# Two-layer transformer with attention, experts, delta-rule recurrence and cross-attention

A Trainium2 kernel in raw Bass, and a series of changes to it. Each change is traced through the code, then its result is given.

`program` builds one list of step functions per engine, and each engine of the block runs its own list in order. Activations for `B` = 4 batches stay in SBUF buffers such as `x_cur`, `x_aux` and `dev`, while matmul results pass through the eight PSUM banks of `ps`. The tensor engine projects, scores and transposes, the scalar engine applies exponentials and evacuates PSUM, the vector engine does norms, masks and sums, and GPSIMD helps with masking and products. Ordering between engines comes from named semaphores: a producer raises one with `then_inc`, a consumer waits for a count, and `link` makes the vector engine wait for its own instruction. Buffers with two or four slots are reused by batch, chunk or unit index, guarded by counts of earlier uses.

## The inputs

The reference program's inputs, by name, type and shape:

~~~text
x: float32 [4, 512, 128]
ctx_1024: float32 [4, 32, 128]
L0_attn_gate_w: float32 [128, 1, 7]
L0_attn_gate_b: float32 [128]
L0_attn_cand_w: float32 [128, 1, 7]
L0_attn_cand_b: float32 [128]
L0_attn_log_decay: float32 [128]
L0_attn_out_w: float32 [128, 128]
L0_attn_out_b: float32 [128]
L0_attn_norm_w: float32 [128]
L0_xattn_ln1_g: float32 [128]
L0_xattn_ln1_b: float32 [128]
L0_xattn_ln2_g: float32 [128]
L0_xattn_ln2_b: float32 [128]
L0_xattn_Wq: float32 [128, 1024]
L0_xattn_Wkv: float32 [128, 2048]
L0_xattn_Wo: float32 [1024, 128]
L0_ffn_Wq: float32 [128, 128]
L0_ffn_bq: float32 [128]
L0_ffn_Wk: float32 [128, 128]
L0_ffn_bk: float32 [128]
L0_ffn_Wv: float32 [128, 128]
L0_ffn_bv: float32 [128]
L0_ffn_Wo: float32 [128, 128]
L0_ffn_bo: float32 [128]
L0_ffn_router_w: float32 [128, 1]
L0_ffn_router_b: float32 [1]
L0_ffn_W1: float32 [4, 128, 512]
L0_ffn_b1: float32 [4, 512]
L0_ffn_W2: float32 [4, 512, 128]
L0_ffn_b2: float32 [4, 128]
L0_ffn_ln1_g: float32 [128]
L0_ffn_ln1_b: float32 [128]
L0_ffn_ln2_g: float32 [128]
L0_ffn_ln2_b: float32 [128]
L1_attn_norm1_w: float32 [128]
L1_attn_norm2_w: float32 [128]
L1_attn_conv_w: float32 [128, 4]
L1_attn_conv_b: float32 [128]
L1_attn_wq: float32 [128, 128]
L1_attn_wk: float32 [128, 128]
L1_attn_wv: float32 [128, 128]
L1_attn_wb: float32 [128, 16]
L1_attn_wa: float32 [128, 16]
L1_attn_wo: float32 [128, 128]
L1_attn_wg: float32 [128, 345]
L1_attn_wu: float32 [128, 345]
L1_attn_wd: float32 [345, 128]
L1_xattn_Wq: float32 [128, 128]
L1_xattn_bq: float32 [128]
L1_xattn_Wk: float32 [128, 128]
L1_xattn_bk: float32 [128]
L1_xattn_Wv: float32 [128, 128]
L1_xattn_bv: float32 [128]
L1_xattn_Wo: float32 [128, 128]
L1_xattn_bo: float32 [128]
L1_ffn_ln1_w: float32 [128]
L1_ffn_ln2_w: float32 [128]
L1_ffn_wqkv: float32 [192, 128]
L1_ffn_wo: float32 [128, 128]
L1_ffn_gate_w: float32 [8, 128]
L1_ffn_w13: float32 [8, 512, 128]
L1_ffn_w2: float32 [8, 128, 256]
~~~

## The kernel

This version passes the check below. Parts that the changes do not touch are left out, as marked.

~~~python
from contextlib import ExitStack
import numpy as np
import concourse.bass as bass
from concourse import mybir
ALU = mybir.AluOpType
ACT = mybir.ActivationFunctionType
AX = mybir.AxisListType
F32 = mybir.dt.float32
I32 = mybir.dt.int32
B, T, D = 4, 512, 128
H, HD = 16, 8
XH, XD = 16, 64
S = 32
KEYS = T + S
QB = T // 128
UNITS = H * QB
E0, C0 = 4, 4
E1, C1 = 8, 2
FI, FC = 345, 3
FW = FI // FC
TAPS, CTAPS = 7, 4
CH = 64
NCH = T // CH
NEG = -1.0e30
B7 = 25
VEC = {}
# ... lines 27 to 33 left out
NVEC = sum(w for _, w in VEC.values())
GROUPS = {
# ... lines 36 to 46 left out
def program(nc, xT, ctxT, vecs, groups, out, stages=6):
    ctx = ExitStack()
    with ctx:
        def sb(name, cols, dt=F32):
            return ctx.enter_context(nc.sbuf_tensor(name, [128, cols], dt))
        sem_of = {}
        def sem(name):
            if name not in sem_of:
                sem_of[name] = ctx.enter_context(nc.semaphore(name))
            return sem_of[name]
# ... lines 57 to 78 left out
        ps = ctx.enter_context(nc.psum_tensor("ps", [128, 8, 512], F32))
        def v(name, i=0, n=1):
            c = VEC[name][0] + i
            return vec[:, c:c + n]
        class Carve:
            def __init__(self):
                self.at = 0
# ... lines 86 to 91 left out
        class Norm:
            count = 0
            def __init__(self, chunks, ready, gain=None, bias=None, eps="eps5", mean=True):
                self.chunks, self.ready, self.gain, self.bias, self.eps, self.mean = chunks, ready, gain, bias, eps, mean
                self.first = Norm.count
                Norm.count += len(chunks)
            def tmp(self, buf, n):
                _, _, w, slot = self.chunks[n]
                return buf[:, slot, 0:w]
# ... lines 101 to 113 left out
            def act(self, e):
# ... lines 115 to 127 left out
                for n, (src, _, w, slot) in enumerate(self.chunks):
                    e.wait_ge(sem("norm_ln"), self.first + n + 1)
                    e.activation(self.tmp(dev, n), self.tmp(dev, n), ACT.Exp, scale=-0.5).then_inc(sem("norm_dev"), 1)
            def dve(self, e):
                if self.mean:
                    for n, (src, _, w, slot) in enumerate(self.chunks):
                        e.wait_ge(sem("norm_mean"), self.first_mean + n + 1)
                        e.tensor_tensor(self.tmp(cent, n), src, ps[:, slot, 0:w],
                                        ALU.subtract).then_inc(sem("norm_cent"), 1)
                for n, (src, dst, w, slot) in enumerate(self.chunks):
                    c = self.tmp(cent, n) if self.mean else src
                    e.wait_ge(sem("norm_dev"), self.first + n + 1)
                    if self.mean:
                        e.wait_ge(sem("norm_cent"), self.first_mean + n + 1)
                    if self.gain is None:
                        e.tensor_tensor(dst, c, self.tmp(dev, n), ALU.mult).then_inc(sem("norm_done"), 1)
                    elif self.bias is None:
                        e.scalar_tensor_tensor(out=dst, in0=c, scalar=v(self.gain), in1=self.tmp(dev, n),
                                               op0=ALU.mult, op1=ALU.mult).then_inc(sem("norm_done"), 1)
                    else:
                        e.scalar_tensor_tensor(out=self.tmp(cent, n), in0=c, scalar=v(self.gain),
                                               in1=self.tmp(dev, n), op0=ALU.mult,
                                               op1=ALU.mult).then_inc(sem("norm_scaled"), 1)
                        e.wait_ge(sem("norm_scaled"), self.scaled + n + 1)
                        e.tensor_scalar(dst, self.tmp(cent, n), v(self.bias), None,
                                        ALU.add).then_inc(sem("norm_done"), 1)
            def done(self, n):
                return sem("norm_done"), self.first + n + 1
# ... lines 156 to 164 left out
        def batches(src, dst):
            return [(src[:, b, :], dst[:, b, :], T, b) for b in range(B)]
        def counted(name, base=0, step=1):
            return [(sem(name), base + step * (b + 1)) for b in range(B)]
        pe_steps, act_steps, dve_steps, pool_steps, sp_steps = [], [], [], [], []
        final = None
        def add_norm(n):
            pe_steps.append(n.pe)
            act_steps.append(n.act)
            dve_steps.append(n.dve)
        link_count = [0]
        def link(e, ins):
            link_count[0] += 1
            ins.then_inc(sem("dve_link"), 1)
            e.wait_ge(sem("dve_link"), link_count[0])
# ... lines 180 to 184 left out
        P = TAPS // 2
# ... lines 186 to 192 left out
        def load_x(e):
            e.dma_start(vec[:, :], vecs).then_inc(sem("load_vec"), 16)
            e.dma_start(x_cur[:, :, :], xT).then_inc(sem("load_x"), 16)
            e.dma_start(x_pad[:, :, P:P + T], xT).then_inc(sem("load_x"), 16)
            e.dma_start(ctx_in[:, :], ctxT).then_inc(sem("load_ctx"), 16)
        sp_steps += [load_x, load_first]
        def b1_dve(e):
# ... lines 200 to 230 left out
        def b1_pe(e):
            e.wait_ge(sem("load_wA"), 16)
            for b in range(B):
                e.wait_ge(sem("b1_scan"), b + 1)
                e.matmul(ps[:, b, :], wt["out_w"], hid[:, b, :], start=True, stop=True).then_inc(sem("b1_proj"), 1)
        pe_steps.append(b1_pe)
        act_steps.append(b1_act)
# ... lines 238 to 240 left out
        def residual(name, k, prev):
            def f(e):
                for b in range(B):
                    e.wait_ge(*prev.done(b))
                    e.tensor_tensor(x_aux[:, b, :], x_aux[:, b, :], x_cur[:, b, :], ALU.add).then_inc(sem(name), 1)
            return f
# ... lines 247 to 250 left out
        class Attn:
            def __init__(self, k, wide=False, causal=False):
                self.k, self.wide, self.causal = k, wide, causal
                self.base = k * B * UNITS
# ... lines 255 to 277 left out
            def keys(self, u):
                return (u % QB + 1) * 128 if self.causal else (KEYS if self.wide else T)
            def s_view(self, u):
                if self.wide:
                    return ps[:, 2 * (u % 2):2 * (u % 2) + 2, 0:KEYS // 2]
                return ps[:, u % 4, 0:self.keys(u)]
            def p_view(self, u):
                if self.wide:
                    return self.p[:, u % 4, :].rearrange("p (a k) -> p a k", a=2)
                return self.p[:, u % 4, 0:self.keys(u)]
# ... lines 288 to 331 left out
            def transpose(self, e, b, u):
                n = self.base + b * UNITS + u
                e.wait_ge(sem("prob_done"), n + 1)
                if n >= 2:
                    e.wait_ge(sem("evacuated"), n - 1)
                for k in range((u % QB + 1) if self.causal else 4):
                    i = e.transpose(ps[:, 4 + u % 2, k * 128:k * 128 + 128], self.p[:, u % 4, k * 128:k * 128 + 128],
                                    ident)
                if self.wide:
                    if u % QB == 0 and b * XH + u // QB >= 1:
                        e.wait_ge(sem("ctx_probs"), b * XH + u // QB)
                    i = e.transpose(ps[0:S, 6, (u % QB) * 128:(u % QB) * 128 + 128], self.p[:, u % 4, T:KEYS], ident)
                i.then_inc(sem("transposed"), 1)
            def evacuate(self, e, b, u):
# ... lines 346 to 353 left out
                e.copy(self.pt[:, h % self.slots, 0:kk, q * 128:q * 128 + 128],
                       ps[:, 4 + u % 2, 0:kk * 128].rearrange("p (k q) -> p k q", k=kk)).then_inc(sem("evacuated"), 1)
            def pv(self, e, b, g):
                per, w = self.per, 128 // self.per
                h0 = g * per
                e.wait_ge(sem("evacuated"), self.base + b * UNITS + (h0 + per) * QB)
                if self.wide:
                    e.wait_ge(sem("ctx_probs"), b * XH + h0 + per)
                    self.bank_wait(e)
                elif self.pv0 + b * (H // per) + g >= 1:
                    e.wait_ge(sem("pv_read"), self.pr0 + b * (H // per) + g)
                bank = 7 if self.wide else 6
                for k in range(4):
                    for j in range(per):
                        h = h0 + j
                        q0 = k * 128 if self.causal else 0
                        i = e.matmul(ps[w * j:w * j + w, bank, q0:T], self.vv[:, k, h * w:h * w + w],
                                     self.pt[:, h % self.slots, k, q0:T], start=(k == 0),
                                     stop=(k == 3 and not self.wide), skip_group_check=True)
                if self.wide:
                    for j in range(per):
                        h = h0 + j
                        i = e.matmul(ps[w * j:w * j + w, bank, :], self.vc[0:S, h * w:h * w + w],
                                     self.ptc[0:S, h % self.slots, :], start=False, stop=True, skip_group_check=True)
                i.then_inc(sem("pv_done"), 1)
                if self.wide:
                    self.bank_used()
        if stages >= 2:
# ... lines 382 to 390 left out
            def ot_of(g):
                return (ot_lo if g < 4 else ot_hi)[:, g % 4, :]
            def b2_pe(e):
                uses = [0]
                def b7_wait(e2):
                    if uses[0] >= 1:
                        e2.wait_ge(sem("bank7_read"), uses[0])
                def b7_used():
                    uses[0] += 1
# ... lines 400 to 418 left out
                for b in range(B):
# ... lines 420 to 434 left out
                    for i in range(UNITS + 8):
# ... lines 436 to 444 left out
                        if r == 6 and hp >= 1:
                            at.pv(e, b, hp - 1)
                    b7_wait(e)
                    for hp in range(8):
# ... lines 449 to 483 left out
                def kread(b, hp):
                    written[0] += 1
                    e.wait_ge(sem("bank7_written"), written[0])
                    e.tensor_copy(at.kt[:, hp % 2, 0:T], ps[:, 7, :]).then_inc(sem("bank7_read"), 1)
# ... lines 488 to 534 left out
        def narrow(at, src, src_ready, dst, tag, load, wq, wk, wv, wo, rope=None, biased=False):
# ... lines 536 to 538 left out
            SC = HD ** -0.5
            proj, read, outs = sem(tag + "_proj"), sem(tag + "_proj_read"), sem(tag + "_out")
            qrdy = sem(tag + "_q_ready")
            def pe(e):
                e.wait_ge(sem("load_" + load), 16)
                e.wait_ge(*src_ready[B - 1])
                for b in range(B):
                    if b:
                        e.wait_ge(sem("evacuated"), at.base + b * UNITS)
                        e.wait_ge(sem(tag + "_res"), b)
                    mats = [wt[w] for w in ([wq, rope[0], wk, rope[1]] if rope else [wq, wk])]
                    for j in range(nproj):
                        if j >= 4:
# ... lines 552 to 555 left out
                        else:
                            i = e.matmul(ps[:, 4 + j % 4, :], src[:, b, k * 128:k * 128 + 128], wt[wv], start=True,
                                         stop=True)
                        i.then_inc(proj, 1)
                    e.wait_ge(read, nproj * (b + 1))
                    for i in range(UNITS + 4):
                        if i < UNITS:
                            at.scores(e, b, i)
                        if 2 <= i < UNITS + 2:
                            at.transpose(e, b, i - 2)
                        if i >= 19 and (i - 19) % 16 == 0:
                            at.pv(e, b, (i - 19) // 16)
                    e.wait_ge(sem("pv_read"), at.pr0 + 4 * (b + 1))
                    for g in range(4):
                        i = e.matmul(ps[:, 7, :], wt[wo][:, g * 128:g * 128 + 128], at.ot[:, g, :], start=(g == 0),
                                     stop=(g == 3))
                    i.then_inc(outs, 1)
            def act(e):
                for b in range(B):
                    for i in range(UNITS + 2):
                        if i < UNITS:
                            at.exp(e, b, i)
                        if i >= 2:
                            at.evacuate(e, b, i - 2)
            def dve(e):
                def rotate(b, j, dst_, scale):
                    e.wait_ge(proj, nproj * b + j + 1)
                    e.scalar_tensor_tensor(out=dev[:, j, :], in0=ps[:, 4 + j, :], scalar=scale, in1=wt["cos"],
                                           op0=ALU.mult, op1=ALU.mult).then_inc(read, 1)
                    e.wait_ge(proj, nproj * b + j + 2)
                    e.scalar_tensor_tensor(out=dev[:, j + 1, :], in0=ps[:, 5 + j, :], scalar=scale, in1=wt["sin"],
                                           op0=ALU.mult, op1=ALU.mult).then_inc(read, 1)
                    e.wait_ge(read, nproj * b + j + 2)
                    return e.tensor_tensor(dst_, dev[:, j, :], dev[:, j + 1, :], ALU.add)
                for b in range(B):
                    if b:
                        e.wait_ge(sem("q_masked"), at.qm0 + b * H)
                        e.wait_ge(sem("scored"), at.base + b * UNITS)
                    if rope:
                        if b:
                            e.wait_ge(qrdy, b)
                            e.wait_ge(sem(tag + "_k_ready"), b)
                        rotate(b, 0, at.qt, SC).then_inc(qrdy, 1)
                        rotate(b, 2, at.kt, 1.0).then_inc(sem(tag + "_k_ready"), 1)
                    else:
                        e.wait_ge(proj, nproj * b + 1)
                        e.tensor_scalar(at.qt, ps[:, 4, :], v("f_bq"), SC, ALU.add, ALU.mult).then_inc(read, 1)
                        e.wait_ge(proj, nproj * b + 2)
                        e.tensor_scalar(at.kt, ps[:, 5, :], v("f_bk"), None, ALU.add).then_inc(read, 1)
                    if b:
                        e.wait_ge(sem("pv_done"), at.pv0 + 4 * b)
                    for k in range(4):
                        j = nproj - 4 + k
                        e.wait_ge(proj, nproj * b + j + 1)
                        e.tensor_copy(at.vv[:, k, :], ps[:, 4 + j % 4, :]).then_inc(read, 1)
                    for i in range(UNITS + 5):
                        if i < UNITS:
                            at.neg_max(e, b, i)
                        if 1 <= i <= UNITS:
                            at.normalise(e, b, i - 1)
                        if i >= 20 and (i - 20) % 16 == 0:
                            g = (i - 20) // 16
                            e.wait_ge(sem("pv_done"), at.pv0 + 4 * b + g + 1)
                            if b and g == 0:
                                e.wait_ge(outs, b)
                            if biased:
                                o = e.tensor_scalar(at.ot[:, g, :], ps[:, 6, :], v("f_bv", g), None, ALU.add)
                            else:
                                o = e.tensor_copy(at.ot[:, g, :], ps[:, 6, :])
                            o.then_inc(sem("pv_read"), 1)
                    e.wait_ge(outs, b + 1)
                    if biased:
                        o = e.scalar_tensor_tensor(out=dst[:, b, :], in0=ps[:, 7, :], scalar=v("f_bo"),
                                                   in1=x_cur[:, b, :], op0=ALU.add, op1=ALU.add)
                    else:
                        o = e.tensor_tensor(dst[:, b, :], ps[:, 7, :], x_cur[:, b, :], ALU.add)
                    o.then_inc(sem(tag + "_res"), 1)
            def pool(e):
                for b in range(B):
                    for h in range(H):
                        n = b * H + h
                        if h == 0:
                            e.wait_ge(qrdy if rope else read, (b + 1) if rope else nproj * b + 1)
                        if n >= 2:
                            e.wait_ge(sem("scored"), at.base + (n - 1) * QB)
# ... lines 641 to 646 left out
        if stages >= 3:
# ... lines 648 to 657 left out
            key_i = c(T).bitcast(I32)
            W1, W2 = wt["W1"], wt["W2"]
            NI = E0 * C0
            def moe_pe(e):
                e.wait_ge(sem("load_wM0"), 16)
                def route(b):
# ... lines 664 to 666 left out
                    if b >= 2:
                        e.wait_ge(sem("key_read"), b - 1)
                    e.matmul(ps[:, 6 + b % 2, :], wt["router"], x_aux[:, b, :], start=True,
                             stop=True).then_inc(sem("routed"), 1)
                def down(b, i):
# ... lines 672 to 703 left out
            def moe_dve(e):
                def masks(b):
# ... lines 706 to 720 left out
                    i.then_inc(sem("masks"), 1)
                def total(b):
                    e.wait_ge(sem("moe_down"), (b + 1) * NI)
                    e.wait_ge(sem("masks"), b + 1)
                    link(e, e.tensor_tensor(x_aux[:, b, :], ps[:, 4 + b % 2, :], x_aux[:, b, :], ALU.add))
                    for ex in range(E0):
                        i = e.scalar_tensor_tensor(out=x_aux[:, b, :], in0=mask[:, b % 2, ex, :],
                                                   scalar=v("f_b2", ex), in1=x_aux[:, b, :], op0=ALU.mult, op1=ALU.add)
                        if ex < E0 - 1:
                            link(e, i)
                    i.then_inc(sem("b3_sum"), 1)
# ... lines 732 to 752 left out
        def gated(tag, per, rows, src, src_done, w_gate, w_up, w_down, act_r, weight=None, load=None, weight_ready=None,
# ... lines 754 to 757 left out
            R = rows
# ... lines 759 to 793 left out
            def dve(e):
                for step in extra.get("dve_first", ()):
                    step(e)
                for b in range(B):
                    for i in range(per):
                        n = b * per + i
                        e.wait_ge(s_silu, n + 1)
                        e.tensor_tensor(act_r[0:R, n % 4, :], act_r[0:R, n % 4, :], ps[0:R, 2 + n % 2, :],
                                        ALU.mult).then_inc(s_prod, 1)
                        if "dve" in extra:
                            extra["dve"](e, b, i)
                    e.wait_ge(s_down, (b + 1) * per)
                    extra["total"](e, b).then_inc(sem(tag + "_sum"), 1)
            def pool(e):
                for b in range(B):
# ... lines 809 to 820 left out
        if stages >= 4:
# ... lines 822 to 834 left out
            xp = hist_flat[:, 0:B * (T + CTAPS - 1)].rearrange("p (b t) -> p b t", b=B)
            r_k, r_q, coef = dev[:, 0, :], dev[:, 1, :], dev[:, 2, :]
            o_tok = cent.rearrange("p b t -> p (b t)").rearrange("p (t j) -> p t j", j=4)
            PADW = CTAPS - 1
            n = make_norm([(x_cur[:, b, :], xp[:, b, PADW:], T, b) for b in range(B)],
                          [final.done(b) for b in range(B)], gain="norm1_w", eps="eps6", mean=False)
            add_norm(n)
            n4 = n
            cols = [("a_s", 0), ("b_s", 0)] + [("k_s", d) for d in range(8)] + [("q_s", d) for d in range(8)] \
                + [("v_s", j) for j in range(4)]
            def b4_pe(e):
                e.wait_ge(sem("load_wD"), 16)
                e.wait_ge(sem("b4_xc"), 1)
                for g, (w, d) in enumerate(cols):
# ... lines 849 to 852 left out
                    for b in range(B):
                        i = e.matmul(ps[32 * b:32 * b + 32, g % 8, :], wt[w][:, d * 32:d * 32 + 32], x_aux[:, b, :],
                                     start=True, stop=True)
                    i.then_inc(sem("b4_proj"), 1)
            def b4_act(e):
# ... lines 858 to 867 left out
                for n_, r in enumerate((r_k, r_q)):
                    e.wait_ge(sem("b4_len"), n_ + 1)
                    e.activation(r, r, ACT.Ln, bias=v("eps6")).then_inc(sem("b4_ln"), 1)
                    e.wait_ge(sem("b4_ln"), n_ + 1)
                    e.activation(r, r, ACT.Exp, scale=-0.5).then_inc(sem("b4_rlen"), 1)
            def per_d(x, n_=HD):
                return x.unsqueeze(2).to_broadcast([128, T, n_])
            def b4_dve(e):
                e.memset(zero, 0.0)
# ... lines 877 to 898 left out
                e.wait_ge(sem("b4_square"), 1)
                e.tensor_reduce(r_k, k_neg[:, :, :], AX.X, ALU.add).then_inc(sem("b4_len"), 1)
                e.wait_ge(sem("b4_square"), 2)
                e.tensor_reduce(r_q, q_sq[:, :, :], AX.X, ALU.add).then_inc(sem("b4_len"), 1)
                link(e, e.tensor_tensor(coef, alpha, beta, ALU.mult))
                e.wait_ge(sem("b4_rlen"), 1)
                link(e, e.scalar_tensor_tensor(out=k_neg[:, :, :], in0=k_beta[:, :, :], scalar=-1.0, in1=per_d(r_k),
                                               op0=ALU.mult, op1=ALU.mult))
                link(e, e.tensor_tensor(coef, coef, r_k, ALU.mult))
                link(e, e.tensor_tensor(k_beta[:, :, :], k_beta[:, :, :], per_d(coef), ALU.mult))
                e.wait_ge(sem("b4_rlen"), 2)
                def outputs(ch):
                    e.wait_ge(sem("b4_qprod"), ch + 1)
                    return e.tensor_reduce(o_tok[:, ch * CH:(ch + 1) * CH, :], hist[:, ch % 2, :, :, :], AX.X, ALU.add)
                done = 0
                prev = zero
                for t in range(T):
                    ch, s_ = t // CH, t % CH
                    if s_ == 0:
                        e.wait_ge(sem("b4_vset"), ch + 1)
                        if ch >= 2:
                            link(e, outputs(ch - 2))
                    term = terms[:, ch % 2, s_, :, :]
                    cur = hist[:, ch % 2, s_, :, :]
                    bc = lambda x: x.unsqueeze(1).to_broadcast([128, 4, HD])
                    if done:
                        e.wait_ge(sem("b4_scan"), done)
                    e.tensor_tensor(term[:, :, 0:HD], prev, bc(k_beta[:, t, :]), ALU.mult).then_inc(sem("b4_scan"), 1)
                    e.wait_ge(sem("b4_scan"), done + 1)
                    e.tensor_reduce(delta[:, t % 2, :], term, AX.X, ALU.add).then_inc(sem("b4_scan"), 1)
                    e.wait_ge(sem("b4_scan"), done + 2)
                    e.tensor_tensor(rank1[:, t % 2, :, :], bc(k_neg[:, t, :]),
                                    delta[:, t % 2, :].unsqueeze(2).to_broadcast([128, 4, HD]),
                                    ALU.mult).then_inc(sem("b4_scan"), 1)
                    e.wait_ge(sem("b4_scan"), done + 3)
                    e.scalar_tensor_tensor(out=cur, in0=prev, scalar=alpha[:, t:t + 1], in1=rank1[:, t % 2, :, :],
                                           op0=ALU.mult, op1=ALU.add).then_inc(sem("b4_scan"), 1)
                    done += 4
                    prev = cur
                outputs(NCH - 2)
                link(e, outputs(NCH - 1))
                e.tensor_tensor(o_tok, o_tok, per_d(r_q, 4), ALU.mult).then_inc(sem("b4_o"), 1)
                for b in range(B):
                    e.wait_ge(sem("b4_mix"), b + 1)
                    e.tensor_tensor(x_aux[:, b, :], ps[:, b, :], x_cur[:, b, :], ALU.add).then_inc(sem("b4_h"), 1)
            def b4_pool(e):
                def vset(ch):
                    if ch >= 2:
                        e.wait_ge(sem("b4_scan"), 4 * CH * (ch - 1))
                    e.tensor_copy(terms[:, ch % 2, :, :, HD], v_neg[:, ch * CH:(ch + 1) * CH, :]).then_inc(
                        sem("b4_vset"), 1)
                e.wait_ge(sem("b4_dve_read"), 20)
                vset(0)
                vset(1)
                for ch in range(NCH):
                    e.wait_ge(sem("b4_scan"), min(4 * CH * (ch + 1) + 4, 4 * T))
                    h4 = hist[:, ch % 2, :, :, :]
                    q4 = q_raw[:, ch * CH:(ch + 1) * CH, :].unsqueeze(2).to_broadcast([128, CH, 4, HD])
                    e.tensor_tensor(h4, h4, q4, ALU.mult).then_inc(sem("b4_qprod"), 1)
                    if ch + 2 < NCH:
                        vset(ch + 2)
            def b4_pe2(e):
                e.wait_ge(sem("b4_o"), 1)
                for b in range(B):
                    for j in range(4):
                        i = e.matmul(ps[:, b, :], wt["o_s"][:, (b * 4 + j) * 128:(b * 4 + j + 1) * 128],
                                     o_tok[:, :, j], start=(j == 0), stop=(j == 3))
                    i.then_inc(sem("b4_mix"), 1)
# ... lines 967 to 973 left out
            n = make_norm([(x_aux[:, b, :], hn[:, b, :], T, b) for b in range(B)], counted("b4_h"), gain="norm2_w",
                          eps="eps6", mean=False)
            add_norm(n)
            def b4_total(e, b):
                link(e, e.tensor_tensor(x_aux[:, b, :], ps[:, 4 + b % 2, :], x_aux[:, b, :], ALU.add))
                return e.tensor_tensor(x_aux[:, b, :], x_aux[:, b, :], x_cur[:, b, :], ALU.add)
            gated("b4f", FC, FW, hn, [n.done(b) for b in range(B)],
                  lambda i: wt["wg"][:, i * FW:(i + 1) * FW], lambda i: wt["wu"][:, i * FW:(i + 1) * FW],
                  lambda i: wt["wd"][0:FW, i * 128:(i + 1) * 128], act4, extra={"total": b4_total})
            n = make_norm(batches(x_aux, x_cur), counted("b4f_sum"))
            add_norm(n)
            final = n
        if stages >= 5:
# ... lines 987 to 995 left out
            fin5 = final
            N5 = B * QB
            def b5_pe(e):
                e.wait_ge(sem("load_wE"), 16)
                e.wait_ge(*fin5.done(B - 1))
                for b in range(B):
                    e.matmul(ps[:, b, :], wt["c_Wq"], x_cur[:, b, :], start=True, stop=True).then_inc(sem("b5_proj"), 1)
                e.wait_ge(sem("load_ctx"), 16)
                e.matmul(ps[:, 4, 0:B * S], wt["c_Wk"], ctx_in[:, :], start=True, stop=True).then_inc(sem("b5_proj"), 1)
                for b in range(B):
                    for r in range(4):
                        i = e.matmul(ps[32 * r:32 * r + 32, 5, b * 128:b * 128 + 128], ctx_in[:, b * S:b * S + S],
                                     wt["c_Wv"], start=True, stop=True)
                i.then_inc(sem("b5_proj"), 1)
                e.wait_ge(sem("b5_blocks"), 1)
                def pv(b):
                    e.wait_ge(sem("b5_evac"), QB * (b + 1))
                    if b >= 2:
                        e.wait_ge(sem("b5_heads"), b - 1)
                    for k in range(4):
                        i = e.matmul(ps[:, 4 + b % 2, :], vblk[:, b, k, :], ptc[:, b % 2, k, :], start=(k == 0),
                                     stop=(k == 3))
                    i.then_inc(sem("b5_pv"), 1)
                def outp(b):
                    e.wait_ge(sem("b5_heads"), b + 1)
                    if b >= 2:
                        e.wait_ge(sem("b5_sum"), b - 1)
                    e.matmul(ps[:, 6 + b % 2, :], wt["c_Wo"], oc[:, b % 2, :], start=True,
                             stop=True).then_inc(sem("b5_out"), 1)
                for n_ in range(N5 + 6):
                    b, q = n_ // QB, n_ % QB
                    if n_ < N5:
                        if n_ >= 2:
                            e.wait_ge(sem("b5_shift"), n_ - 1)
                        e.matmul(ps[:, n_ % 2, :], qc[:, b, q * 128:q * 128 + 128], kblk[:, b, :, :], start=True,
                                 stop=True).then_inc(sem("b5_score"), 1)
                    if 2 <= n_ < N5 + 2:
                        m = n_ - 2
                        e.wait_ge(sem("b5_prob"), m + 1)
                        if m >= 2:
                            e.wait_ge(sem("b5_evac"), m - 1)
                        for k in range(4):
                            i = e.transpose(ps[:, 2 + m % 2, k * 128:k * 128 + 128], pc[:, m % 4, 4 * k:4 * k + 4, :],
                                            ident)
                        i.then_inc(sem("b5_turn"), 1)
                    if n_ >= 7 and (n_ - 7) % 4 == 0:
                        pv((n_ - 7) // 4)
                    if n_ >= 9 and (n_ - 9) % 4 == 0:
                        outp((n_ - 9) // 4)
            def b5_act(e):
                for n_ in range(N5 + 2):
                    if n_ < N5:
                        e.wait_ge(sem("b5_shift"), n_ + 1)
                        e.activation(pc[:, n_ % 4, :, :], pc[:, n_ % 4, :, :], ACT.Exp).then_inc(sem("b5_exp"), 1)
                    if n_ >= 2:
                        m = n_ - 2
                        b, q = m // QB, m % QB
                        e.wait_ge(sem("b5_turn"), m + 1)
                        if b >= 2 and q == 0:
                            e.wait_ge(sem("b5_pv"), b - 1)
                        e.copy(ptc[:, b % 2, :, q * 128:q * 128 + 128],
                               ps[:, 2 + m % 2, :].rearrange("p (k q) -> p k q", k=4)).then_inc(sem("b5_evac"), 1)
            def b5_dve(e):
                for b in range(B):
                    e.wait_ge(sem("b5_proj"), b + 1)
                    e.tensor_scalar(qc[:, b, :], ps[:, b, :], v("c_bq"), HD ** -0.5, ALU.add, ALU.mult)
                e.wait_ge(sem("b5_proj"), 5)
                link(e, e.tensor_scalar(kc, ps[:, 4, 0:B * S].rearrange("p (b s) -> p b s", b=B), v("c_bk"), None,
                                        ALU.add))
                e.wait_ge(sem("b5_proj"), 6)
                for b in range(B):
                    e.tensor_tensor(kblk[:, b, :, :], kc[:, b, :].unsqueeze(1).to_broadcast([128, H, S]),
                                    v("head_mask", 0, H).unsqueeze(2).to_broadcast([128, H, S]), ALU.mult)
                    i = e.tensor_tensor(vblk[:, b, :, :],
                                        ps[:, 5, b * 128:b * 128 + 128].unsqueeze(1).to_broadcast([128, 4, 128]),
                                        wt["v_mask"].rearrange("p (c n) -> p c n", c=4), ALU.mult)
                i.then_inc(sem("b5_blocks"), 1)
                def heads(b):
                    e.wait_ge(sem("b5_pv"), b + 1)
                    if b >= 2:
                        e.wait_ge(sem("b5_out"), b - 1)
                    e.tensor_scalar(oc[:, b % 2, :], ps[:, 4 + b % 2, :], v("c_bv"), None,
                                    ALU.add).then_inc(sem("b5_heads"), 1)
                def total(b):
                    e.wait_ge(sem("b5_out"), b + 1)
                    e.scalar_tensor_tensor(out=x_aux[:, b, :], in0=ps[:, 6 + b % 2, :], scalar=v("c_bo"),
                                           in1=x_cur[:, b, :], op0=ALU.add, op1=ALU.add).then_inc(sem("b5_sum"), 1)
                hs = lambda x: x.unsqueeze(2).to_broadcast([128, H, S])
                for n_ in range(N5 + 7):
                    if n_ < N5:
                        a = n_ % 4
                        score = ps[:, n_ % 2, :].rearrange("p (h s) -> p h s", h=H)
                        e.wait_ge(sem("b5_score"), n_ + 1)
                        link(e, e.tensor_reduce(st5[:, 0, a, :], score, AX.X, ALU.max))
                        if n_ >= 4:
                            e.wait_ge(sem("b5_turn"), n_ - 3)
                        e.tensor_tensor(pc[:, a, :, :], score, hs(st5[:, 0, a, :]),
                                        ALU.subtract).then_inc(sem("b5_shift"), 1)
                    if 1 <= n_ <= N5:
                        m, a = n_ - 1, (n_ - 1) % 4
                        e.wait_ge(sem("b5_exp"), m + 1)
                        link(e, e.tensor_reduce(st5[:, 1, a, :], pc[:, a, :, :], AX.X, ALU.add))
                        link(e, e.reciprocal(st5[:, 2, a, :], st5[:, 1, a, :]))
                        e.tensor_tensor(pc[:, a, :, :], pc[:, a, :, :], hs(st5[:, 2, a, :]),
                                        ALU.mult).then_inc(sem("b5_prob"), 1)
                    if n_ >= 8 and (n_ - 8) % 4 == 0:
                        heads((n_ - 8) // 4)
                    if n_ >= 10 and (n_ - 10) % 4 == 0:
                        total((n_ - 10) // 4)
            pe_steps.append(b5_pe)
            act_steps.append(b5_act)
            dve_steps.append(b5_dve)
            n = make_norm(batches(x_aux, x_cur), counted("b5_sum"))
            add_norm(n)
            final = n
        if stages >= 6:
            n6 = make_norm(batches(x_cur, x_aux), [final.done(b) for b in range(B)], gain="m_ln1_w", mean=False)
            add_norm(n6)
            at6 = Attn(2, causal=True)
            at6.idx = 1
            narrow(at6, x_aux, [n6.done(b) for b in range(B)], at6.x2, "b6", "wF", "m_q", "m_k", "m_v", "m_wo",
                   rope=("m_qr", "m_kr"))
            x2 = at6.x2
            n7 = make_norm(batches(x2, x_aux), counted("b6_res"), gain="m_ln2_w", mean=False)
            add_norm(n7)
            c = Carve()
            wide_w = c(2 * E1 * T).rearrange("p (a e t) -> p a e t", a=2, e=E1)
            act6 = c(4 * T).rearrange("p (s t) -> p s t", s=4)
            w_pad = c(QB * 128).rearrange("p (q n) -> p q n", q=QB)
            w_T = c(T)
            r8 = [c(QB * E1).rearrange("p (q e) -> p q e", q=QB) for _ in range(6)]
            r1 = [c(QB) for _ in range(8)]
            assert c.at <= 16384 + 2048 + 1024 + 1024 + 2048
            sel = wt["sel"].rearrange("p (e n) -> p e n", e=E1)
            rank = v("tie_rank", 0, QB * E1).rearrange("p (q e) -> p q e", q=QB)
            def r_logit(e, b):
                if b:
                    e.wait_ge(sem("r_wide"), 8 * b)
                for q in range(QB):
                    i = e.matmul(ps[:, 6, q * E1:q * E1 + E1], x_aux[:, b, q * 128:q * 128 + 128], wt["m_gate"],
                                 start=True, stop=True)
                i.then_inc(sem("r_logit"), 1)
# ... lines 1138 to 1148 left out
            def r_exp(e, b):
                e.wait_ge(sem("r_shift"), b + 1)
                e.activation(r8[0], r8[0], ACT.Exp).then_inc(sem("r_exp"), 1)
# ... lines 1152 to 1216 left out
            def b6_total(e, b):
                link(e, e.tensor_tensor(x_aux[:, b, :], ps[:, 4 + b % 2, :], x2[:, b, :], ALU.add))
                return e.tensor_tensor(x_aux[:, b, :], x_aux[:, b, :], x_cur[:, b, :], ALU.add)
            def first_pe(e):
                r_logit(e, 0)
# ... lines 1222 to 1224 left out
            def first_act(e):
                r_exp(e, 0)
                for ex in range(E1):
                    r_wide(e, 0, ex)
            def first_dve(e):
# ... lines 1230 to 1232 left out
                r_turned(e, 0)
            w13, w2 = wt["w13"], wt["w2"]
            def w13_of(i, half):
                ex, k = i // C1, i % C1
                at_ = ex * 512 + half * 256 + k * 128
                return w13[:, at_:at_ + 128]
            gated("b6f", E1 * C1, 128, x_aux, [n7.done(b) for b in range(B)], lambda i: w13_of(i, 0),
                  lambda i: w13_of(i, 1), lambda i: w2[:, i * 128:(i + 1) * 128], act6, load="wM1",
                  weight=lambda b, i: wide_w[:, b % 2, i // C1, :], weight_ready=lambda b: (sem("r_wide"), E1 * (b + 1)),
                  extra={"pe": pe_extra, "act": act_extra, "dve": dve_extra, "total": b6_total,
                         "pe_first": [first_pe], "act_first": [first_act], "dve_first": [first_dve]})
            n = make_norm(batches(x_aux, x_cur), counted("b6f_sum"))
# ... lines 1245 to 1254 left out
        def _(eng):
            for step in sp_steps:
                step(eng)
        @block.tensor
        def _(eng):
            for step in pe_steps:
                step(eng)
        @block.scalar
        def _(eng):
            for step in act_steps:
                step(eng)
        @block.vector
        def _(eng):
            for step in dve_steps:
                step(eng)
        @block.gpsimd
        def _(eng):
            for step in pool_steps:
                step(eng)
def feature_major(a):
    return np.ascontiguousarray(np.transpose(a, (2, 0, 1)))
def spread_rows(w):
    n = w.shape[1]
    out = np.zeros((4, 32, 4, n), w.dtype)
    out[:, :8] = np.transpose(w.reshape(4, 4, 8, n), (1, 2, 0, 3))
    return out.reshape(128, 4 * n)
def spread_cols(w):
    out = np.zeros((128, 16, 32), w.dtype)
    out[:, :, :8] = w.reshape(128, 16, 8)
    return out.reshape(128, 512)
def layouts(i):
    f = np.float32
    one = lambda a: np.asarray(a).reshape(-1, 1)
    vec = {
# ... lines 1289 to 1306 left out
        "tie_rank": np.tile(np.arange(E1, 0, -1).astype(f), (128, 4)),
    }
    for n, (_, w) in VEC.items():
        assert vec[n].shape == (128, w), (n, vec[n].shape)
    tr = np.transpose
# ... lines 1312 to 1317 left out
    ang = np.arange(T, dtype=f)[:, None] * inv[None, :]
    cos, sin = np.cos(ang).astype(f), np.sin(ang).astype(f)
    cosT = np.tile(np.concatenate([cos, cos], 1).T, (16, 1))
    sinT = np.tile(np.concatenate([-sin, sin], 1).T, (16, 1))
# ... lines 1322 to 1328 left out
    vm = (np.arange(128)[:, None, None] // 32 + 4 * np.arange(4)[None, :, None]
          == np.arange(128)[None, None, :] // 8).astype(f).reshape(128, 512)
# ... lines 1331 to 1334 left out
    mats = {
# ... lines 1336 to 1340 left out
        "W1": tr(i["L0_ffn_W1"], (1, 0, 2)).reshape(128, 2048),
        "W2": tr(i["L0_ffn_W2"].reshape(16, 128, 128), (1, 0, 2)).reshape(128, 2048),
        "q_s": dhv(ws[0]), "k_s": dhv(ws[1]),
        "v_s": tr(i["L1_attn_wv"].reshape(128, 32, 4), (0, 2, 1)).reshape(128, 128),
        "b_s": np.repeat(i["L1_attn_wb"], 2, 1), "a_s": np.repeat(i["L1_attn_wa"], 2, 1),
        "o_s": o_s.reshape(128, 2048), "wg": i["L1_attn_wg"], "wu": i["L1_attn_wu"], "wd": wd.reshape(128, 384),
        "c_Wq": tr(i["L1_xattn_Wq"]), "c_Wk": tr(i["L1_xattn_Wk"]), "c_Wv": tr(i["L1_xattn_Wv"]),
        "c_Wo": tr(i["L1_xattn_Wo"]), "v_mask": vm,
        "m_q": tr(qkv[:128]), "m_qr": tr(swap(qkv[:128])), "m_k": tr(mk), "m_kr": tr(swap(mk)),
        "m_v": spread_cols(tr(mv)), "m_wo": spread_rows(tr(i["L1_ffn_wo"])), "m_gate": tr(i["L1_ffn_gate_w"]),
        "cos": cosT, "sin": sinT, "causal": causal, "sel": sel.reshape(128, 1024),
        "w13": tr(i["L1_ffn_w13"], (2, 0, 1)).reshape(128, 4096),
        "w2": tr(i["L1_ffn_w2"].reshape(8, 128, 2, 128), (3, 0, 2, 1)).reshape(128, 2048),
    }
    arrays = {"xT": feature_major(i["x"]), "ctxT": feature_major(i["ctx_1024"]).reshape(128, B * S),
              "vecs": np.concatenate([vec[n] for n in VEC], 1)}
    for g, cols in GROUPS.items():
        for n, w in cols:
            assert mats[n].shape == (128, w), (n, mats[n].shape)
        arrays[g] = np.concatenate([mats[n] for n, _ in cols], 1)
    return {k: np.ascontiguousarray(a) for k, a in arrays.items()}
def kernel(**inputs):
    import concourse.bacc as _bacc
    from concourse.bass_utils import run_bass_kernel_spmd as _run
    arrays = layouts(inputs)
    nc = _bacc.Bacc("TRN2", target_bir_lowering=False, num_devices=1)
    aps = {k: nc.dram_tensor(k + "_dram", a.shape, F32, kind="ExternalInput").ap() for k, a in arrays.items()}
    out = nc.dram_tensor("out_dram", (128, B, T), F32, kind="ExternalOutput").ap()
    program(nc, aps["xT"], aps["ctxT"], aps["vecs"], {g: aps[g] for g in GROUPS}, out)
    r = _run(nc, [{k + "_dram": a for k, a in arrays.items()}], core_ids=[0])
    return np.ascontiguousarray(np.transpose(r.results[0]["out_dram"], (1, 2, 0)))
~~~

## The check

Each version is built for the chip and then run in the instruction-level simulator with its race detector on. The run must end, and the outputs must be finite and agree with the reference within bounds. A version can fail by a data race (a PSUM bank conflict among them), a semaphore race, a deadlock, NaN or inf, wrong values, a read of memory that it has not written, or a refusal by the build. The simulator fills memory that was never written with NaN and refuses most reads of bytes that still belong to an earlier tile.

## Change 1, to the kernel above

~~~diff
--- before.py
+++ after.py
@@ -580,21 +580,18 @@
             def dve(e):
                 def rotate(b, j, dst_, scale):
                     e.wait_ge(proj, nproj * b + j + 1)
-                    e.scalar_tensor_tensor(out=dev[:, j, :], in0=ps[:, 4 + j, :], scalar=scale, in1=wt["cos"],
+                    e.scalar_tensor_tensor(out=dev[:, 0, :], in0=ps[:, 4 + j % 4, :], scalar=scale, in1=wt["cos"],
                                            op0=ALU.mult, op1=ALU.mult).then_inc(read, 1)
                     e.wait_ge(proj, nproj * b + j + 2)
-                    e.scalar_tensor_tensor(out=dev[:, j + 1, :], in0=ps[:, 5 + j, :], scalar=scale, in1=wt["sin"],
+                    e.scalar_tensor_tensor(out=dev[:, 1, :], in0=ps[:, 5 + j % 4, :], scalar=scale, in1=wt["sin"],
                                            op0=ALU.mult, op1=ALU.mult).then_inc(read, 1)
                     e.wait_ge(read, nproj * b + j + 2)
-                    return e.tensor_tensor(dst_, dev[:, j, :], dev[:, j + 1, :], ALU.add)
+                    return e.tensor_tensor(dst_, dev[:, 0, :], dev[:, 1, :], ALU.add)
                 for b in range(B):
                     if b:
                         e.wait_ge(sem("q_masked"), at.qm0 + b * H)
                         e.wait_ge(sem("scored"), at.base + b * UNITS)
                     if rope:
-                        if b:
-                            e.wait_ge(qrdy, b)
-                            e.wait_ge(sem(tag + "_k_ready"), b)
                         rotate(b, 0, at.qt, SC).then_inc(qrdy, 1)
                         rotate(b, 2, at.kt, 1.0).then_inc(sem(tag + "_k_ready"), 1)
                     else:
@@ -1042,6 +1039,8 @@
                         pv((n_ - 7) // 4)
                     if n_ >= 9 and (n_ - 9) % 4 == 0:
                         outp((n_ - 9) // 4)
+                pv(B - 1)
+                outp(B - 1)
             def b5_act(e):
                 for n_ in range(N5 + 2):
                     if n_ < N5:
@@ -1081,7 +1080,7 @@
                     e.scalar_tensor_tensor(out=x_aux[:, b, :], in0=ps[:, 6 + b % 2, :], scalar=v("c_bo"),
                                            in1=x_cur[:, b, :], op0=ALU.add, op1=ALU.add).then_inc(sem("b5_sum"), 1)
                 hs = lambda x: x.unsqueeze(2).to_broadcast([128, H, S])
-                for n_ in range(N5 + 7):
+                for n_ in range(N5 + 6):
                     if n_ < N5:
                         a = n_ % 4
                         score = ps[:, n_ % 2, :].rearrange("p (h s) -> p h s", h=H)
@@ -1102,6 +1101,8 @@
                         heads((n_ - 8) // 4)
                     if n_ >= 10 and (n_ - 10) % 4 == 0:
                         total((n_ - 10) // 4)
+                heads(B - 1)
+                total(B - 1)
             pe_steps.append(b5_pe)
             act_steps.append(b5_act)
             dve_steps.append(b5_dve)
@@ -1359,13 +1360,16 @@
             assert mats[n].shape == (128, w), (n, mats[n].shape)
         arrays[g] = np.concatenate([mats[n] for n, _ in cols], 1)
     return {k: np.ascontiguousarray(a) for k, a in arrays.items()}
-def kernel(**inputs):
-    import concourse.bacc as _bacc
-    from concourse.bass_utils import run_bass_kernel_spmd as _run
-    arrays = layouts(inputs)
-    nc = _bacc.Bacc("TRN2", target_bir_lowering=False, num_devices=1)
+def build(arrays, stages=6):
+    import concourse.bacc as bacc
+    nc = bacc.Bacc("TRN2", target_bir_lowering=False, num_devices=1)
     aps = {k: nc.dram_tensor(k + "_dram", a.shape, F32, kind="ExternalInput").ap() for k, a in arrays.items()}
     out = nc.dram_tensor("out_dram", (128, B, T), F32, kind="ExternalOutput").ap()
-    program(nc, aps["xT"], aps["ctxT"], aps["vecs"], {g: aps[g] for g in GROUPS}, out)
-    r = _run(nc, [{k + "_dram": a for k, a in arrays.items()}], core_ids=[0])
+    program(nc, aps["xT"], aps["ctxT"], aps["vecs"], {g: aps[g] for g in GROUPS}, out, stages)
+    return nc
+def kernel(**inputs):
+    from concourse.bass_utils import run_bass_kernel_spmd
+    arrays = layouts(inputs)
+    nc = build(arrays)
+    r = run_bass_kernel_spmd(nc, [{k + "_dram": a for k, a in arrays.items()}], core_ids=[0])
     return np.ascontiguousarray(np.transpose(r.results[0]["out_dram"], (1, 2, 0)))
~~~

This makes both `rotate` calls share `dev[:, 0, :]` and `dev[:, 1, :]`, drops two waits, appends `pv`, `outp`, `heads` and `total` calls for `B - 1`, shortens the DVE loop and adds `build`. Two things are to be checked: whether each `rotate` overwrites `dev` only after the earlier add has read it, and whether the appended calls touch `oc` and PSUM banks 5 and 7 only after their other users finish.

In `narrow`, `rotate(b, 0, at.qt, SC)` ends in an add that reads `dev[:, 0, :]` and `dev[:, 1, :]` and raises `qrdy`. `rotate(b, 2, at.kt, 1.0)` then writes `dev[:, 0, :]` after waiting only on `proj`, which the tensor engine raises. Nothing orders that write behind the add, so this place is a fault. It lies in stage 6, whose vector steps follow `b5_dve`, so the b5 code is met first.

With `range(N5 + 6)`, `n_` ends at 21. `heads` runs at 8, 12, 16 and 20, so `heads(3)` is already in the loop. The appended `heads(B - 1)` follows it directly and writes `oc[:, 1, :]` again. It waits for `b5_pv` at 4, raised by the loop's `pv(3)`, and `b5_out` at 2, raised by `outp(1)`. Neither depends on the first `heads(3)`, so the two writes are unordered.

The doubled `pv(3)` and `outp(3)` also rewrite banks 5 and 7 unguarded, but they queue behind the first `outp(3)`, which needs `b5_heads` at 4. The unordered `oc` write comes first and is a data race.

Verdict: it fails with a data race.

Result: the version failed with a data race.

~~~text
RaceCondition: Single-core race (core 0)
WRITE(arena) without proper synchronization with prior op WRITE(arena) which is DVE instruction #4177, but this WRITE is only synchronized with DVE instructions through #4175.
Prior Instruction I-24322 : DVE TensorScalarPtr wait:S[b5_out]>=2 out=[dt.float32@arena_set+12928:[[25600, 128], [1, 512]]] in=[dt.float32@ps_set+2560:[[4096, 128], [1, 512]], dt.float32@vec_set+64:[[120, 128], [1, 1]]] op0=AluOpType.add reverse0=False op1=AluOpType.bypass reverse1=False apply_transpose=False is_tensor_scalar_addr=False is_scalar_tensor_tensor=False is_tensor_tensor_scan=False negate_second_output=False  update:S[b5_heads]++1
[cut]
~~~

## Change 2, to the kernel above

~~~diff
--- before.py
+++ after.py
@@ -592,9 +592,6 @@
                         e.wait_ge(sem("q_masked"), at.qm0 + b * H)
                         e.wait_ge(sem("scored"), at.base + b * UNITS)
                     if rope:
-                        if b:
-                            e.wait_ge(qrdy, b)
-                            e.wait_ge(sem(tag + "_k_ready"), b)
                         rotate(b, 0, at.qt, SC).then_inc(qrdy, 1)
                         rotate(b, 2, at.kt, 1.0).then_inc(sem(tag + "_k_ready"), 1)
                     else:
~~~

This removes the waits on `qrdy` and `tag + "_k_ready"` that precede the `rotate` calls for every batch after the first. Two things are to be checked: whether the remaining `q_masked` and `scored` waits order the new writes of `at.qt` and `at.kt` after the previous batch's writes and reads, and whether the `dev` slots are rewritten only after the previous batch's adds have read them.

`qrdy` and `tag + "_k_ready"` are raised by the two `rotate` adds, so on the vector engine the removed waits only waited for that engine's own earlier adds. Readers elsewhere keep their guards: `q_masked` at `at.qm0 + b * H`, sixteen masks per finished batch, and `scored` at `at.base + b * UNITS`, 64 units per batch.

The adds are covered by another chain. Every batch ends on the vector engine with `e.wait_ge(outs, b + 1)`. The tensor engine raises `outs` only after `e.wait_ge(sem("pv_read"), at.pr0 + 4 * (b + 1))`, and the fourth `pv_read` of a batch comes from a vector copy issued behind both adds. The Trainium skill's page "PSUM — Partial Sum Buffer" calls the VectorE queue strict FIFO, and the race messages above count a vector instruction as synchronized together with all those before it ("through"), so that finished copy implies finished adds. Rewrites of `at.qt` and `at.kt` follow it.

`rotate(b, 0, ...)` uses `dev` slots 0 and 1, and `rotate(b, 2, ...)` uses slots 2 and 3, so the two calls of one batch never share a slot. Across batches, the adds that read those slots are the same adds, finished before `outs` releases the next batch.

Verdict: it passes the check.

Result: the version passed the check.

## Change 3, on top of change 2

~~~diff
--- before.py
+++ after.py
@@ -580,13 +580,13 @@
             def dve(e):
                 def rotate(b, j, dst_, scale):
                     e.wait_ge(proj, nproj * b + j + 1)
-                    e.scalar_tensor_tensor(out=dev[:, j, :], in0=ps[:, 4 + j, :], scalar=scale, in1=wt["cos"],
+                    e.scalar_tensor_tensor(out=dev[:, 0, :], in0=ps[:, 4 + j % 4, :], scalar=scale, in1=wt["cos"],
                                            op0=ALU.mult, op1=ALU.mult).then_inc(read, 1)
                     e.wait_ge(proj, nproj * b + j + 2)
-                    e.scalar_tensor_tensor(out=dev[:, j + 1, :], in0=ps[:, 5 + j, :], scalar=scale, in1=wt["sin"],
+                    e.scalar_tensor_tensor(out=dev[:, 1, :], in0=ps[:, 5 + j % 4, :], scalar=scale, in1=wt["sin"],
                                            op0=ALU.mult, op1=ALU.mult).then_inc(read, 1)
                     e.wait_ge(read, nproj * b + j + 2)
-                    return e.tensor_tensor(dst_, dev[:, j, :], dev[:, j + 1, :], ALU.add)
+                    return e.tensor_tensor(dst_, dev[:, 0, :], dev[:, 1, :], ALU.add)
                 for b in range(B):
                     if b:
                         e.wait_ge(sem("q_masked"), at.qm0 + b * H)
@@ -1356,13 +1356,16 @@
             assert mats[n].shape == (128, w), (n, mats[n].shape)
         arrays[g] = np.concatenate([mats[n] for n, _ in cols], 1)
     return {k: np.ascontiguousarray(a) for k, a in arrays.items()}
-def kernel(**inputs):
-    import concourse.bacc as _bacc
-    from concourse.bass_utils import run_bass_kernel_spmd as _run
-    arrays = layouts(inputs)
-    nc = _bacc.Bacc("TRN2", target_bir_lowering=False, num_devices=1)
+def build(arrays, stages=6):
+    import concourse.bacc as bacc
+    nc = bacc.Bacc("TRN2", target_bir_lowering=False, num_devices=1)
     aps = {k: nc.dram_tensor(k + "_dram", a.shape, F32, kind="ExternalInput").ap() for k, a in arrays.items()}
     out = nc.dram_tensor("out_dram", (128, B, T), F32, kind="ExternalOutput").ap()
-    program(nc, aps["xT"], aps["ctxT"], aps["vecs"], {g: aps[g] for g in GROUPS}, out)
-    r = _run(nc, [{k + "_dram": a for k, a in arrays.items()}], core_ids=[0])
+    program(nc, aps["xT"], aps["ctxT"], aps["vecs"], {g: aps[g] for g in GROUPS}, out, stages)
+    return nc
+def kernel(**inputs):
+    from concourse.bass_utils import run_bass_kernel_spmd
+    arrays = layouts(inputs)
+    nc = build(arrays)
+    r = run_bass_kernel_spmd(nc, [{k + "_dram": a for k, a in arrays.items()}], core_ids=[0])
     return np.ascontiguousarray(np.transpose(r.results[0]["out_dram"], (1, 2, 0)))
~~~

This makes both `rotate` calls use `dev[:, 0, :]` and `dev[:, 1, :]`, indexes their PSUM banks with `j % 4`, and moves program construction into `build`. Two things are to be checked: whether the second `rotate` overwrites `dev` only after the first one's add has read it, and whether the waits on `proj` and `read` still cover the banks and products that each `rotate` reads.

`rotate(b, 0, at.qt, SC)` writes its two products to `dev[:, 0, :]` and `dev[:, 1, :]`, waits for `read` at `nproj * b + 2`, and issues the add that reads both slots and raises `qrdy`. `rotate(b, 2, at.kt, 1.0)` follows on the same engine, and its first product now writes `dev[:, 0, :]`. Before that write it waits only for `proj` at `nproj * b + 3`.

`proj` is raised by projections on the tensor engine, while the add raises `qrdy`, and the vector engine no longer waits on `qrdy` in the version it starts from. The last finished vector instruction it has proof of is the second product, through the `read` wait. That product precedes the add. The overwrite of `dev[:, 0, :]` is therefore unordered against the add's read of it, already in batch 0, which is a data race.

The second place is sound: `j % 4` for `j` = 0 and 2 still selects banks 4, 5 and 6, 7, each behind its own `proj` count, and `read` still covers both products before each add. `build` records the same calls with `stages=6`.

Verdict: it fails with a data race.

Result: the version failed with a data race.

~~~text
RaceCondition: Single-core race (core 0)
WRITE(dev) without proper synchronization with prior op READ(dev) which is DVE instruction #4193, but this WRITE is only synchronized with DVE instructions through #4192.
Prior Instruction I-24349 : DVE TensorTensor wait:S[b6_proj_read]>=2 out=[dt.float32@arena_set+18432:[[25600, 128], [1, 512]]] in=[dt.float32@dev_set:[[2048, 128], [1, 512]], dt.float32@dev_set+512:[[2048, 128], [1, 512]]] op=AluOpType.add  update:S[b6_q_ready]++1
[cut]
~~~
